# A change to a kernel

A Trainium2 kernel in raw Bass. Each change is traced through the code before it is run; then its result is given, and at the end why.

## The inputs

From the reference program:

~~~python
kernel_name = 'mk_gnn_preln_d4_gnn_r8_6fb394'
~~~

The reference program's inputs, by name, type and shape:

~~~text
x: float32 [6250, 96]
src: int32 [200000]
dst: int32 [200000]
edge_attr_32: float32 [200000, 32]
L0_gnn_W1_l: float32 [96, 96]
L0_gnn_b1: float32 [96]
L0_gnn_W1_r: float32 [96, 96]
L0_gnn_W2_l: float32 [96, 96]
L0_gnn_b2: float32 [96]
L0_gnn_W2_r: float32 [96, 96]
L1_gnn_W_self: float32 [96, 96]
L1_gnn_W_neigh: float32 [96, 96]
L1_gnn_b: float32 [96]
L2_gnn_W1_msg: float32 [96, 96]
L2_gnn_W1_edge: float32 [32, 96]
L2_gnn_W1_root: float32 [96, 96]
L2_gnn_b1: float32 [96]
L2_gnn_W2_msg: float32 [96, 96]
L2_gnn_W2_edge: float32 [32, 96]
L2_gnn_W2_root: float32 [96, 96]
L2_gnn_b2: float32 [96]
L3_gnn_W1: float32 [96, 96]
L3_gnn_b1: float32 [96]
L3_gnn_W2: float32 [96, 96]
L3_gnn_b2: float32 [96]
L3_gnn_gn1_w: float32 [96]
L3_gnn_gn1_b: float32 [96]
L3_gnn_gn1_a: float32 [96]
L3_gnn_gn2_w: float32 [96]
L3_gnn_gn2_b: float32 [96]
L3_gnn_gn2_a: float32 [96]
~~~

## The kernel

This version passes the check below. Parts that the changes do not touch are left out, as marked.

~~~python
from contextlib import ExitStack
import concourse.bass as bass
from concourse import mybir
P = 128
N, E, D, DE = 6250, 200000, 96, 32
TILES = -(-N // P)
NPAD = TILES * P
GROUP = 7
GROUPS = TILES // GROUP
HALF = 16
STEP = 2 * HALF
STEPS = -(-E // (P * STEP))
SLOTS = STEPS * STEP
TAIL = E - (P - 1) * SLOTS
MAIN, REST = 112, 15
QUAD = P // DE
BIG = 3.4028235e38
PAD_NODE = 8191
SRC_BITS = 13
WIN = 8
WINDOWS = NPAD // WIN
ROW = 32
ROWS = P * SLOTS // ROW
WIN_TILES = 3
# ... lines 25 to 30 stand in the diff
A_BUFS = 4
PARTS = 3
EPS = 1e-5
WEIGHTS = ["L0_gnn_W1_l", "L0_gnn_W1_r", "L0_gnn_W2_l", "L0_gnn_W2_r", "L1_gnn_W_self",
           "L1_gnn_W_neigh", "L2_gnn_W1_msg", "L2_gnn_W1_root", "L2_gnn_W2_msg",
           "L2_gnn_W2_root", "L3_gnn_W1", "L3_gnn_W2"]
BIASES = {"L0_gnn_W1_l": "L0_gnn_b1", "L0_gnn_W2_l": "L0_gnn_b2", "L1_gnn_W_self": "L1_gnn_b",
          "L2_gnn_W1_root": "L2_gnn_b1", "L2_gnn_W2_root": "L2_gnn_b2",
          "L3_gnn_W1": "L3_gnn_b1", "L3_gnn_W2": "L3_gnn_b2"}
NORMS = ["L3_gnn_gn1_w", "L3_gnn_gn1_b", "L3_gnn_gn1_a", "L3_gnn_gn2_w", "L3_gnn_gn2_b",
         "L3_gnn_gn2_a"]
STAGES = [
# ... lines 43 to 64 left out
    ("graphnorm", 1, "h2", "x"),
]
def numbered():
    seen = {}
    for i, s in enumerate(STAGES):
# ... lines 70 to 76 stand in the diff
    def __call__(self, ins):
# ... lines 78 to 87 stand in the diff
    return how, sum(s[2] == how for s in PASSES[:k])
def build(nc, a, out):
    f32, bf16, i32, f8 = mybir.dt.float32, mybir.dt.bfloat16, mybir.dt.int32, mybir.dt.float8e4
    ALU = mybir.AluOpType
    ACT = mybir.ActivationFunctionType
    AX = mybir.AxisListType
    with ExitStack() as ctx:
        def sb(name, shape, dt=f32):
            return ctx.enter_context(nc.sbuf_tensor(name, shape, dt))
        def sem(name):
            return ctx.enter_context(nc.semaphore(name))
# ... lines 99 to 105 stand in the diff
        h = sb("h_sb", [P, TILES, D])
        h2 = sb("h2_sb", [P, TILES, D])
        agg = sb("agg_sb", [P, TILES, D])
        tmp = sb("tmp_sb", [P, TILES, D])
        node_tile = {"x": x, "h": h, "h2": h2, "agg": agg, "agg2": tmp}
        src = sb("src_sb", [P, SLOTS + STEP], i32)
        dst_f = sb("dst_f", [P, SLOTS])
        keep = sb("keep", [P, SLOTS])
        idx_stage = sb("idx_stage", [P, 2, HALF], i32)
        keep_stage = sb("keep_stage", [P, 2, HALF])
        edge_buf = sb("edge_buf", [P, 2 * HALF * (2 * D + DE)])
# ... lines 117 to 122 left out
        eaT = sb("eaT", [P, 2, HALF // QUAD, P])
        fix_row = sb("fix_row", [P, D])
        fixed = sb("fixed", [P, D])
# ... lines 126 to 152 stand in the diff
            for v in shape[1:]:
                n *= v
            size = {f32: 4, i32: 4, bf16: 2, f8: 1}[dt]
            assert at * 4 + n * size <= TILES * D * 4 and n * size % 4 == 0
            v = tile[:, :, :].rearrange("p t f -> p (t f)")[0:shape[0], at:at + n * size // 4]
            v = v if dt == f32 else v.bitcast(dt)
            names = "abcd"[:len(shape) - 1]
            if len(names) == 1:
# ... lines 161 to 183 stand in the diff
        stat = sb("stat", [P, 2, TILES])
        prev_i = sb("prev_i", [P, 1], i32)
        col = sb("col", [P, 8])
        first_i = sb("first_i", [P, 1], i32)
        start_i = sb("start_i", [P, 1], i32)
        wide = sb("wide", [P, D])
        crossT = sb("crossT", [D, P])
# ... lines 191 to 199 left out
        ps = ctx.enter_context(nc.psum_tensor("ps", [P, 8, 512], f32))
        ps_nodeT = [ps[0:D, 2 * i:2 * i + 2, :].rearrange("p b (t n) -> p (b t) n", n=P)[:, 0:GROUP, :]
                    for i in range(2)]
        ps_out = ps[:, 4:6, :].rearrange("p b (t n) -> p (b t) n", n=P)[:, 0:GROUP, 0:D]
# ... lines 204 to 233 stand in the diff
        projected = sem("projected")
        drained = sem("drained")
# ... lines 236 to 257 left out
        eaT_ready = [sem(f"eaT_ready{i}") for i in range(2)]
        edge_ready = [sem(f"edge_ready{i}") for i in range(2)]
# ... lines 260 to 265 stand in the diff
        rows_ready = sem("rows_ready")
        win_gathered = [sem(f"win_gathered{i}") for i in range(2)]
        decoded_ready = sem("decoded_ready")
        dec_turned = sem("dec_turned")
        colsT_ready = sem("colsT_ready")
        build_hot = sem("build_hot")
        cells_ready = sem("cells_ready")
        cells_copied = sem("cells_copied")
        block_stored = sem("block_stored")
        stage_free = sem("stage_free")
# ... lines 276 to 281 left out
        a_used = [sem(f"a_used{i}") for i in range(A_BUFS)]
        acc_used = sem("acc_used")
        out_stored = sem("out_stored")
        marks = sem("marks")
        EDGE_PARTS = [(0, MAIN), (MAIN, P - 1), (P - 1, P)]
        def by_tile(v):
# ... lines 288 to 294 stand in the diff
        LAST_N = N - LAST * P
        block = ctx.enter_context(nc.Block())
        @block.sync
        def _(sp):
            def load_edges(to, v, done):
                for p0, p1 in EDGE_PARTS:
                    part = v[p0 * SLOTS:min(p1 * SLOTS, E)]
                    w = part.shape[0] // (p1 - p0)
                    sp.dma_start(to[p0:p1, 0:w], part.rearrange("(p s) -> p s", s=w)).then_inc(done, 16)
            def store_running(r, hf, q, n):
                sp.wait_ge(q["scanned"][hf], r + STEPS * n + 2)
                sp.dma_start(running_rows[:, bass.ds(r * (STEP * D) + hf * HALF * D, HALF * D)],
                             run[:, hf, :, :].rearrange("p s f -> p (s f)")).then_inc(q["stored"][hf], 16)
            def load_attributes(r, hf):
                at = bass.ds(r * (STEP * DE) + hf * HALF * DE, HALF * DE)
                for p0, p1 in EDGE_PARTS:
                    v = a["edge_attr_32"][p0 * SLOTS:p1 * SLOTS, :] if p1 < P else edge_tail
                    sp.dma_start(ea[p0:p1, hf, :, :].rearrange("p s f -> p (s f)"),
                                 v.rearrange("(p s) f -> p (s f)", s=SLOTS)[:, at]).then_inc(ea_loaded[hf], 16)
            sp.sem_inc(stage_free, 1)
            sp.wait_ge(zeroed, 1)
            for i, q in enumerate(sets.values()):
                for hf in range(2):
                    sp.dma_start(running_rows[:, (2 * i + hf) * HALF * D:(2 * i + hf + 1) * HALF * D],
                                 run[:, hf, :, :].rearrange("p s f -> p (s f)")).then_inc(q["stored"][hf], 16)
            load_edges(dst_i, a["dst"], dst_loaded)
# ... lines 321 to 329 stand in the diff
                         ).then_inc(loaded, 16)
            for i, name in enumerate(WEIGHTS):
                sp.dma_start(w_all[0:D, i, :], a[name]).then_inc(loaded, 16)
                if name in BIASES:
                    sp.dma_start(w_all[D:D + 1, i, :], a[BIASES[name]].unsqueeze(0)).then_inc(loaded, 16)
            for i, name in enumerate(("L2_gnn_W1_edge", "L2_gnn_W2_edge")):
                for q in range(QUAD):
# ... lines 337 to 359 stand in the diff
                if stage[0] != "edges":
                    continue
                how, n = place(k)
                q = sets[how]
                if how == "sum":
                    with sp.If(dense):
                        with sp.Fori(0, GROUPS) as r:
                            for b in range(GROUP):
                                uses = len(range(b % A_BUFS, GROUP, A_BUFS))
                                sp.wait_ge(a_used[b % A_BUFS], r * uses + uses * GROUPS * n + b // A_BUFS + 1)
# ... lines 370 to 378 left out
                else:
# ... lines 380 to 383 left out
                    with sp.Fori(0, STEPS - 1) as r:
                        for hf in range(2):
                            store_running(r, hf, q, n)
                            sp.wait_ge(ea_turned[hf], r + STEPS * n + 1)
                            load_attributes(r + 1, hf)
                    for hf in range(2):
                        store_running(STEPS - 1, hf, q, n)
            sp.wait_ge(stage_done, len(STAGES))
            sp.dma_start(by_tile(out[0:LAST * P, :]), x[:, 0:LAST, :]).then_inc(out_stored, 16)
            sp.dma_start(out[LAST * P:N, :], x[0:LAST_N, LAST, :]).then_inc(out_stored, 16)
# ... lines 394 to 422 stand in the diff
                        pool.wait_ge(q["table_stored"], 16 * (n + 1))
                        pool.wait_ge(q["idx_ready"][hf], r + (STEPS + 1) * n + 1)
                        pool.wait_ge(q["scanned"][hf], r + STEPS * n + 1)
                        pool.sem_inc(marks, 1)
                        for s in range(HALF):
                            gather(msg[:, hf, s, :], table, idx_stage[:, hf, s:s + 1], q["gathered"][n][hf])
                for hf in range(2):
                    pool.wait_ge(q["stored"][hf], 16 * STEPS * (n + 1) + 16)
# ... lines 431 to 448 left out
        @block.scalar
        def _(act):
# ... lines 451 to 470 stand in the diff
                if stage[0] in ("norm", "graphnorm"):
                    roots += 1
# ... lines 473 to 475 left out
                elif stage[0] == "project":
                    n = len(stage[1])
                    with act.Fori(0, GROUPS) as r:
                        act.wait_ge(transposed, r + GROUPS * k + 1)
                        for j, (name, _) in enumerate(stage[1]):
                            last = act.copy(node_stage[:, j, :, :],
                                            node_tile[name][:, bass.ds(r * GROUP, GROUP), :])
                        last.then_inc(staged, 1)
                        act.wait_ge(transposed, r + GROUPS * k + 2)
                        act.wait_ge(projected, r + GROUPS * k + 1)
                        for j in range(n):
                            last = act.copy(nodeT[0:D, j, :, :], ps_nodeT[j])
                        last.then_inc(lhs_ready, 1)
                elif stage[0] == "edges" and stage[2] == "max":
                    m = place(k)[1]
                    with act.Fori(0, STEPS) as r:
                        for hf in range(2):
                            act.wait_ge(ea_turned[hf], r + STEPS * m + 1)
                            act.wait_ge(edge_ready[hf], r + STEPS * m + 1)
# ... lines 495 to 539 stand in the diff
            dense = pe.value_load(ok_i[0:1, 0:1], min_val=0, max_val=1)
            def dense_pass(n):
                pe.wait_ge(parts_ready, n + 1)
                with pe.Fori(0, GROUPS) as r:
                    for b in range(GROUP):
# ... lines 545 to 548 left out
                        pe.sem_inc(marks, 1)
                        for t in range(TILES):
                            last = pe.matmul(ps[:, b, 0:PARTS * D], a_buf[:, buf, t, :],
# ... lines 552 to 560 left out
            for i, k, stage in numbered():
# ... lines 562 to 583 left out
                elif stage[0] == "edges":
# ... lines 585 to 590 left out
                    else:
                        with pe.Fori(0, STEPS) as r:
                            for hf in range(2):
# ... lines 594 to 602 left out
                                for g in range(HALF // QUAD):
                                    last = pe.matmul(ps_edge[:, g, :], eaT[:, hf, g, :],
# ... lines 605 to 609 left out
        def _(dve):
# ... lines 611 to 613 left out
            for s in (drained, edge_used, *sets["sum"]["scanned"], *sets["max"]["scanned"]):
                dve.sem_inc(s, 1)
            dve.sem_inc(acc_used, GROUP)
            dve.sem_inc(build_hot, 1)
            def end_stage(ins, i):
                ins.then_inc(stage_done, 1)
                dve.wait_ge(stage_done, i + 1)
            def over_tiles(v):
# ... lines 622 to 630 stand in the diff
            dve.wait_ge(ready, 1)
# ... lines 632 to 645 stand in the diff
            chain(dve.tensor_copy(prev_f, prev_i[:, :]))
            chain(dve.tensor_tensor(join, dst_f[:, 0:1], prev_f, ALU.is_equal))
            chain(dve.tensor_tensor(full, dst_f[:, 0:1], dst_f[:, SLOTS - 1:SLOTS], ALU.is_equal))
            chain(dve.tensor_tensor(cross, join, full, ALU.mult))
            chain(dve.tensor_scalar(scratch, dst_f[:, :], dst_f[:, 0:1], None, ALU.is_equal, ALU.add,
                                    accum_out=first_n))
            chain(dve.tensor_tensor(first_f, start_f, first_n, ALU.add))
# ... lines 653 to 701 stand in the diff
                key = win_keys[:, par, :]
                chain(dve.tensor_scalar(d, key, SRC_BITS, None, ALU.logical_shift_right))
                chain(dve.tensor_scalar(t, key, 7, 63, ALU.logical_shift_right, ALU.bitwise_and))
                if g >= 2:
                    dve.wait_ge(dec_turned, g - 1)
                chain(dve.scalar_tensor_tensor(out=decoded[:, par, 0, :], in0=d, scalar=float(TILES), in1=t,
# ... lines 708 to 735 stand in the diff
            dve.tensor_scalar(ok_i[:, :], ps_bad, 0.0, None, ALU.is_equal).then_inc(ok_ready, 1)
            dve.wait_ge(ok_ready, 1)
# ... lines 738 to 910 left out
~~~

## The check

Each version is built for the chip and then run in the instruction-level simulator with its race detector on. The run must end, and the outputs must be finite and agree with the reference within bounds. A version can fail by a data race, a semaphore race, a deadlock, NaN or inf, wrong values, a read of memory that it has not written, or a refusal by the build. The simulator fills memory that was never written with NaN and refuses most reads of bytes that still belong to an earlier tile.

## Change 1, to the kernel above

~~~diff
--- before.py
+++ after.py
@@ -25,6 +25,7 @@
 WIN_ROWS = WIN_TILES * P // ROW
 WIN_GROUP = 112
 WIN_GROUPS = WINDOWS // WIN_GROUP
+WIN_BLOCKS = TILES // WIN_GROUPS
 QUARTER = 4
 CELLS = WIN * TILES
 MAX_COUNT = 16.0
@@ -70,7 +71,7 @@
         yield i, seen.get(s[0], 0), s
         seen[s[0]] = seen.get(s[0], 0) + 1
 PASSES = [s for s in STAGES if s[0] == "edges"]
-LOADS = 3 + 4 + len(WEIGHTS) + len(BIASES) + 2 * QUAD + len(NORMS)
+LOADS = 2 + len(WEIGHTS) + len(BIASES) + 2 * QUAD + len(NORMS)
 class Chain:
     def __init__(self, engine, sem):
         self.engine, self.sem, self.n, self.reg, self.per = engine, sem, 0, None, 0
@@ -78,10 +79,11 @@
         self.n += 1
         ins.then_inc(self.sem, 1)
         self.engine.wait_ge(self.sem, self.n if self.reg is None else self.reg * self.per + self.n)
-    def enter(self, reg, per):
-        self.reg, self.per, self.at = reg, per, self.n
+    def enter(self, reg, per, first=0):
+        self.reg, self.per, self.at, self.first = reg, per, self.n, first
+        self.n -= first * per
     def leave(self, trips):
-        assert self.n == self.at + self.per
+        assert self.n == self.at + self.per - self.first * self.per
         self.n, self.reg = self.at + self.per * trips, None
 def place(k):
     how = PASSES[k][2]
@@ -99,7 +101,8 @@
         table = nc.dram_tensor("table", (NPAD, D), f32, kind="Internal").ap()
         running = nc.dram_tensor("running", (P * SLOTS, D), f32, kind="Internal").ap()
         keys = nc.dram_tensor("keys", (ROWS, ROW), i32, kind="Internal").ap()
-        starts = nc.dram_tensor("starts", (NPAD + WIN,), i32, kind="Internal").ap()
+        sample_rows = nc.dram_tensor("sample_rows", (P, SLOTS // ROW), f32, kind="Internal").ap()
+        starts = nc.dram_tensor("starts", (NPAD + 1,), f32, kind="Internal").ap()
         adjacency = nc.dram_tensor("adjacency", (TILES, P, TILES * P // 2), bf16, kind="Internal").ap()
         edge_tail = nc.dram_tensor("edge_tail", (SLOTS, DE), f32, kind="Internal").ap()
         x = sb("x_sb", [P, TILES, D])
@@ -126,27 +129,30 @@
         chainT = sb("chainT", [D, P + 1])
         ident = sb("ident", [P, P])
         ones = sb("ones", [P, P])
-        upto = sb("upto", [P, P])
         iota_i = sb("iota_i", [P, P], i32)
         iota_b = sb("iota_b", [P, P], bf16)
-        zeros_b = sb("zeros_b", [P, P], bf16)
         over = sb("over", [P, 4 * TILES])
         neg_max = sb("neg_max", [P, 1])
         bad = sb("bad", [P, 2])
         ok_i = sb("ok_i", [P, 1], i32)
         edges_i = sb("edges_i", [1, 1], i32)
         win_i = sb("win_i", [WIN_GROUP, WIN_GROUPS], i32)
-        start_w = sb("start_w", [WIN_GROUP, WIN_GROUPS], i32)
-        next_w = sb("next_w", [WIN_GROUP, WIN_GROUPS], i32)
-        row_w = sb("row_w", [WIN_GROUP, WIN_GROUPS], i32)
+        v_w = sb("v_w", [WIN_GROUP, WIN_GROUPS])
+        v_n = sb("v_n", [P, TILES])
+        node_i = sb("node_i", [P, TILES], i32)
+        samples = sb("samples", [P, TILES])
+        firsts = sb("firsts", [P, P])
+        find_w = [sb(f"find_w{i}", [WIN_GROUP, WIN_GROUPS]) for i in range(2)]
+        find_n = [sb(f"find_n{i}", [P, TILES]) for i in range(2)]
+        idx_w = sb("idx_w", [WIN_GROUP, WIN_GROUPS], i32)
+        idx_n = sb("idx_n", [P, TILES], i32)
         need_w = sb("need_w", [WIN_GROUP, WIN_GROUPS])
         base_w = sb("base_w", [WIN_GROUP, WIN_GROUPS])
         ramp = sb("ramp", [WIN_GROUP, WIN_GROUPS, WIN_ROWS], i32)
-        row_f = sb("row_f", [WIN_GROUP, WIN_GROUPS])
         ramp_f = sb("ramp_f", [WIN_GROUP, WIN_GROUPS, WIN_ROWS])
         rows_w = sb("rows_w", [WIN_GROUP, WIN_GROUPS, WIN_ROWS], i32)
         cols = sb("cols", [P, 2, WIN_TILES, P // WIN])
-        start_n = sb("start_n", [P, TILES], i32)
+        start_n = sb("start_n", [P, TILES])
         iota_c = sb("iota_c", [P, CELLS], mybir.dt.int16)
         def inside(tile, at, shape, dt):
             n = 1
@@ -161,23 +167,23 @@
                 return v
             return v.rearrange(f"p ({' '.join(names)}) -> p {' '.join(names)}",
                                **{c: m for c, m in zip(names, shape[1:])})
-        dst_lo = inside(h2, 0, [P, SLOTS], bf16)
-        dst_hi = inside(h2, SLOTS // 2, [P, SLOTS], bf16)
-        key_i = inside(h2, SLOTS, [P, SLOTS], i32)
-        lo_hot = inside(agg, 0, [P, 2, HALF, P], bf16)
-        hi_hot = inside(agg, HALF * P, [P, 2, HALF, TILES], bf16)
-        win_keys = inside(h, 0, [WIN_GROUP, 2, WIN_TILES * P], i32)
-        win_tmp = inside(h, 2 * WIN_TILES * P, [WIN_GROUP, 2, WIN_TILES * P], i32)
-        decoded = inside(agg, 0, [WIN_GROUP, 2, 2, WIN_TILES * P], f32)
+        part_i = inside(agg, 0, [P, SLOTS], i32)
+        key_i = inside(h2, 0, [P, SLOTS], i32)
+        near_w = inside(agg, SLOTS, [WIN_GROUP, WIN_GROUPS, P], f32)
+        samples_w = inside(agg, SLOTS + WIN_GROUPS * P, [WIN_GROUP, WIN_GROUPS, SLOTS // ROW], f32)
+        keys_w = inside(agg, 2 * SLOTS, [WIN_GROUP, WIN_GROUPS, ROW], i32)
+        near_n = inside(tmp, SLOTS, [P, TILES, P], bf16)
+        samples_n = inside(x, 0, [P, TILES, SLOTS // ROW], f32)
+        keys_n = inside(x, TILES * TILES, [P, TILES, ROW], i32)
+        a_stage = inside(h, 0, [P, TILES, P], f8)
+        win_keys = inside(h, SLOTS, [WIN_GROUP, 2, WIN_TILES * P], i32)
+        win_tmp = inside(h, SLOTS + 2 * WIN_TILES * P, [WIN_GROUP, 2, WIN_TILES * P], i32)
+        decoded = inside(h, SLOTS + 4 * WIN_TILES * P, [WIN_GROUP, 2, 2, WIN_TILES * P], f32)
         colsT = inside(h2, 0, [P, 2, WIN_TILES, WINDOWS], f32)
         cell_hot = inside(tmp, 0, [P, 2, QUARTER * WIN_TILES, CELLS], bf16)
         low_hot = inside(agg, 0, [P, 2, QUARTER * WIN_TILES, P], bf16)
-        a_stage = inside(h, 0, [P, TILES, P], f8)
         junk = inside(agg, QUARTER * WIN_TILES * P, [P, 2, QUARTER * CELLS], f32)
         count = sb("count", [P, TILES])
-        total = sb("total", [P, TILES])
-        before = sb("before", [P, TILES])
-        end_f = sb("end_f", [P, TILES])
         end_i = sb("end_i", [P, TILES], i32)
         some = sb("some", [P, TILES])
         mean_scale = sb("mean_scale", [P, TILES])
@@ -204,30 +210,26 @@
         ps_outw = ps[:, 4:6, :].rearrange("p b (t n) -> p (b t) n", n=P)
         ps_eaT = [ps[:, i, :].rearrange("p (q n) -> p q n", n=P) for i in range(2)]
         ps_edge = ps[:, 2:6, 0:QUAD * D]
-        ps_dec = ps[:, 0:4, 0:WIN_TILES * WIN_GROUP].rearrange("p (b v) (k n) -> p b v k n", v=2, n=WIN_GROUP)
+        ps_dec = ps[:, 0:2 * WIN_TILES, CELLS:CELLS + WIN_GROUP].rearrange("p (v k) n -> p v k n", v=2)
         ps_cells = ps[:, :, 0:CELLS].rearrange("p (b w) c -> p b w c", b=2)
-        ps_acc = ps[:, 0:2, 0:PARTS * D]
         ps_bad = ps[:, 7, 0:1]
-        ps_count = ps[:, 6, 0:TILES]
-        ps_cum = ps[:, 6, 64:64 + TILES]
-        ps_tot = ps[:, 6, 128:128 + TILES]
+        ps_firsts = ps[:, 6, 0:P]
         ps_lastT = ps[0:D, 7, 0:P]
         ps_carry = ps[:, 7, 128:128 + D]
         ps_stat = ps[:, 7, 256:256 + D]
         stage_done = sem("stage_done")
         dve_done = sem("dve_done")
         loaded = sem("loaded")
+        src_loaded = sem("src_loaded")
+        x_loaded = sem("x_loaded")
+        nodes_found = sem("nodes_found")
         dst_loaded = sem("dst_loaded")
         zeroed = sem("zeroed")
         ready = sem("constants_ready")
         pool_made = sem("pool_made")
-        hot_ready = sem("hot_ready")
-        hot_used = sem("hot_used")
-        count_ready = sem("count_ready")
-        count_copied = sem("count_copied")
-        cum_ready = sem("cum_ready")
         wide_ready = sem("wide_ready")
         wideT_ready = sem("wideT_ready")
+        crossT_copied = sem("crossT_copied")
         staged = sem("staged")
         transposed = sem("transposed")
         lhs_ready = sem("lhs_ready")
@@ -260,6 +262,10 @@
         edge_used = sem("edge_used")
         keys_made = sem("keys_made")
         keys_stored = sem("keys_stored")
+        firsts_wide = sem("firsts_wide")
+        firsts_turned = sem("firsts_turned")
+        find_ready = sem("find_ready")
+        found = [sem(f"found{i}") for i in range(4)]
         starts_made = sem("starts_made")
         starts_stored = sem("starts_stored")
         starts_loaded = sem("starts_loaded")
@@ -288,7 +294,6 @@
             return v.rearrange("(t p) f -> p t f", p=P)
         running_rows = running.rearrange("(p s) f -> p (s f)", p=P)
         dst_i = tmp[:, :, :].bitcast(i32).rearrange("p t f -> p (t f)")[:, 0:SLOTS]
-        part_i = agg[:, :, :].bitcast(i32).rearrange("p t f -> p (t f)")[:, 0:SLOTS]
         scratch = h[:, :, :].rearrange("p t f -> p (t f)")[:, 0:SLOTS]
         valid, prev_f, join, full, cross, first_n, first_f, start_f = (col[:, i:i + 1] for i in range(8))
         LAST = TILES - 1
@@ -321,9 +326,10 @@
             with nc.allow_non_contiguous_dma(reason="one word for each partition"):
                 sp.dma_start(prev_i[1:P, :], a["dst"][SLOTS - 1:(P - 1) * SLOTS:SLOTS].unsqueeze(1)
                              ).then_inc(dst_loaded, 16)
-            load_edges(src, a["src"], loaded)
-            sp.dma_start(x[:, 0:LAST, :], by_tile(a["x"][0:LAST * P, :])).then_inc(loaded, 16)
-            sp.dma_start(x[0:LAST_N, LAST, :], a["x"][LAST * P:N, :]).then_inc(loaded, 16)
+            load_edges(src, a["src"], src_loaded)
+            sp.wait_ge(keys_made, 1)
+            sp.dma_start(keys.rearrange("(p r) c -> p (r c)", p=P), key_i).then_inc(keys_stored, 16)
+            sp.dma_start(sample_rows, samples[:, :]).then_inc(keys_stored, 16)
             sp.dma_start(edge_tail[0:TAIL, :], a["edge_attr_32"][E - TAIL:E, :]).then_inc(loaded, 16)
             sp.dma_start(edge_tail[TAIL:SLOTS, :].rearrange("(p q) f -> p (q f)", p=64),
                          run[0:64, :, :, :].rearrange("p a s f -> p (a s f)")[:, 0:(SLOTS - TAIL) * DE // 64]
@@ -337,23 +343,23 @@
                     sp.dma_start(w_edge[q * DE:(q + 1) * DE, i, q, :], a[name]).then_inc(loaded, 16)
             for i, name in enumerate(NORMS):
                 sp.dma_start(norm_p[:, i, :], a[name].unsqueeze(0).to_broadcast([P, D])).then_inc(loaded, 16)
-            sp.wait_ge(keys_made, 1)
-            sp.dma_start(keys.rearrange("(p r) c -> p (r c)", p=P), key_i).then_inc(keys_stored, 16)
+            def store_blocks(first, end):
+                with sp.Fori(first, end) as r:
+                    sp.wait_ge(cells_copied, r * 4 + 4 + 2)
+                    sp.sem_inc(marks, 1)
+                    sp.dma_start(adjacency[bass.ds(r, 1), :, :].rearrange("a p n -> (a p) n"),
+                                 a_stage.rearrange("p t n -> p (t n)").bitcast(bf16)).then_inc(block_stored, 16)
+                    sp.wait_ge(block_stored, r * 16 + 16)
+                    sp.sem_inc(stage_free, 1)
+            store_blocks(0, 5 * WIN_BLOCKS)
             sp.wait_ge(starts_made, 1)
             with nc.allow_non_contiguous_dma(reason="single words: one for each node"):
-                sp.dma_start(starts[0:NPAD].rearrange("(t p) -> p t", p=P), start_n[:, :]).then_inc(starts_stored, 16)
-                sp.dma_start(starts[NPAD:NPAD + 1].unsqueeze(0), edges_i[:, :]).then_inc(starts_stored, 16)
+                sp.dma_start(starts[1:NPAD + 1].rearrange("(t p) -> p t", p=P), find_n[1][:, :]
+                             ).then_inc(starts_stored, 16)
+                sp.dma_start(starts[0:1].unsqueeze(0), keep[0:1, 0:1]).then_inc(starts_stored, 16)
                 sp.wait_ge(starts_stored, 32)
-                for to, first in ((start_w, 0), (next_w, WIN)):
-                    sp.dma_start(to[:, :], starts[first:first + NPAD].rearrange("(g w e) -> w g e", w=WIN_GROUP, e=WIN)
-                                 [:, :, 0]).then_inc(starts_loaded, 16)
-            with sp.Fori(0, TILES) as r:
-                sp.wait_ge(cells_copied, r * 4 + 4 + 2)
-                sp.sem_inc(marks, 1)
-                sp.dma_start(adjacency[bass.ds(r, 1), :, :].rearrange("a p n -> (a p) n"),
-                             a_stage.rearrange("p t n -> p (t n)").bitcast(bf16)).then_inc(block_stored, 16)
-                sp.wait_ge(block_stored, r * 16 + 16)
-                sp.sem_inc(stage_free, 1)
+                sp.dma_start(start_n[:, :], starts[0:NPAD].rearrange("(t p) -> p t", p=P)).then_inc(starts_loaded, 16)
+            store_blocks(5 * WIN_BLOCKS, TILES)
             sp.wait_ge(ok_ready, 1)
             dense = sp.value_load(ok_i[0:1, 0:1], min_val=0, max_val=1)
             for i, k, stage in numbered():
@@ -394,29 +400,38 @@
             sp.wait_ge(out_stored, 32)
         @block.gpsimd
         def _(pool):
-            pool.memset(ident[:, :], 0.0)
-            pool.memset(upto[:, :], 1.0).then_inc(pool_made, 1)
+            pool.memset(ident[:, :], 0.0).then_inc(pool_made, 1)
             pool.wait_ge(pool_made, 1)
             pool.affine_select(out=ident[:, :], in_=ident[:, :], compare_op=ALU.not_equal, fill=1.0,
                                base=0, pattern=[[-1, P]], channel_multiplier=1)
-            pool.affine_select(out=upto[:, :], in_=upto[:, :], compare_op=ALU.is_ge, fill=0.0,
-                               base=0, pattern=[[1, P]], channel_multiplier=-1)
             pool.iota(iota_i[:, :], pattern=[[1, P]], base=0, channel_multiplier=0)
             pool.iota(iota_c[:, :], pattern=[[1, CELLS]], base=0, channel_multiplier=0)
             pool.iota(win_i[:, :], pattern=[[WIN_GROUP, WIN_GROUPS]], base=0, channel_multiplier=1)
             pool.iota(ramp[:, :, :], pattern=[[0, WIN_GROUPS], [1, WIN_ROWS]], base=0, channel_multiplier=0)
+            pool.iota(node_i[:, :], pattern=[[P, TILES]], base=1, channel_multiplier=1)
             pool.iota(start_i[:, :], pattern=[[0, 1]], base=0, channel_multiplier=SLOTS).then_inc(ready, 1)
             def gather(to, frm, idx, done):
                 pool.indirect_dma_start(to, None, frm, bass.IndirectOffsetOnAxis(ap=idx, axis=0)
                                         ).then_inc(done, 16)
+            pool.wait_ge(keys_stored, 32)
+            for i, (to, frm, idx) in enumerate(((samples_w, sample_rows, idx_w), (keys_w, keys, idx_w))):
+                pool.wait_ge(find_ready, i + 1)
+                for g in range(WIN_GROUPS):
+                    gather(to[:, g, :], frm, idx[:, g:g + 1], found[i])
             pool.wait_ge(rows_ready, 1)
-            pool.wait_ge(keys_stored, 16)
             for g in range(WIN_GROUPS):
                 if g >= 2:
                     pool.wait_ge(decoded_ready, g - 1)
                 for row in range(WIN_ROWS):
                     gather(win_keys[:, g % 2, row * ROW:(row + 1) * ROW], keys, rows_w[:, g, row:row + 1],
                            win_gathered[g % 2])
+            for i, (to, frm) in enumerate(((samples_n, sample_rows), (keys_n, keys))):
+                pool.wait_ge(find_ready, i + 3)
+                for t in range(TILES):
+                    gather(to[:, t, :], frm, idx_n[:, t:t + 1], found[i + 2])
+            pool.wait_ge(nodes_found, 1)
+            pool.dma_start(x[:, 0:LAST, :], by_tile(a["x"][0:LAST * P, :])).then_inc(x_loaded, 16)
+            pool.dma_start(x[0:LAST_N, LAST, :], a["x"][LAST * P:N, :]).then_inc(x_loaded, 16)
             def edge_pass(q, n):
                 with pool.Fori(0, STEPS) as r:
                     for hf in range(2):
@@ -451,20 +466,23 @@
             for s in (lhs_ready, *eaT_ready):
                 act.sem_inc(s, 1)
             act.sem_inc(cells_copied, 2)
+            def copy_keys(g):
+                act.wait_ge(dec_turned, g + 1)
+                act.copy(colsT[:, :, :, g * WIN_GROUP:(g + 1) * WIN_GROUP], ps_dec).then_inc(colsT_ready, 1)
+            copy_keys(0)
             for g in range(WIN_GROUPS):
-                act.wait_ge(dec_turned, g + 1)
-                act.copy(colsT[:, :, :, g * WIN_GROUP:(g + 1) * WIN_GROUP], ps_dec[:, g % 2, :, :, :]
-                         ).then_inc(colsT_ready, 1)
-            with act.Fori(0, TILES) as r:
-                act.wait_ge(stage_free, r + 1)
-                for c in range(4):
-                    cells = ps_cells[:, c % 2, :, :]
-                    act.wait_ge(cells_ready, r * 4 + c + 3)
-                    act.activation(junk[:, c % 2, :].rearrange("p (w c) -> p w c", c=CELLS), cells, ACT.Relu,
-                                   bias=neg_max[:, :], accum_out=over[:, bass.ds(r * 4 + c, 1)])
-                    act.copy(a_stage[:, :, c * 32:(c + 1) * 32].rearrange("p t (w d) -> p w d t", d=WIN),
-                             cells.rearrange("p w (d t) -> p w d t", t=TILES), saturate=False
-                             ).then_inc(cells_copied, 1)
+                if g + 1 < WIN_GROUPS:
+                    copy_keys(g + 1)
+                with act.Fori(g * WIN_BLOCKS, (g + 1) * WIN_BLOCKS) as r:
+                    act.wait_ge(stage_free, r + 1)
+                    for c in range(4):
+                        cells = ps_cells[:, c % 2, :, :]
+                        act.wait_ge(cells_ready, r * 4 + c + 3)
+                        act.activation(junk[:, c % 2, :].rearrange("p (w c) -> p w c", c=CELLS), cells, ACT.Relu,
+                                       bias=neg_max[:, :], accum_out=over[:, bass.ds(r * 4 + c, 1)])
+                        act.copy(a_stage[:, :, c * 32:(c + 1) * 32].rearrange("p t (w d) -> p w d t", d=WIN),
+                                 cells.rearrange("p w (d t) -> p w d t", t=TILES), saturate=False
+                                 ).then_inc(cells_copied, 1)
             roots = 0
             for i, k, stage in numbered():
                 act.wait_ge(stage_done, i)
@@ -495,45 +513,40 @@
                             act.copy(eaT[:, hf, :, :], ps_eaT[hf]).then_inc(eaT_ready[hf], 1)
         @block.tensor
         def _(pe):
-            for s in (transposed, projected, hot_used, *edge_ready, *a_used):
+            for s in (transposed, projected, *edge_ready, *a_used):
                 pe.sem_inc(s, 1)
             pe.sem_inc(cells_ready, 2)
             pe.wait_ge(ready, 1)
             pe.wait_ge(zeroed, 1)
-            pe.matmul(ps_count, zeros_b[:, :], zeros_b[:, 0:TILES], start=True, stop=False)
-            with pe.Fori(0, STEPS) as r:
-                for hf in range(2):
-                    pe.wait_ge(hot_ready, r * 2 + hf + 1)
-                    for s in range(HALF):
-                        last = pe.matmul(ps_count, lo_hot[:, hf, s, :], hi_hot[:, hf, s, :],
-                                         start=False, stop=False)
-                    last.then_inc(hot_used, 1)
-            pe.matmul(ps_count, zeros_b[:, :], zeros_b[:, 0:TILES], start=False, stop=True).then_inc(count_ready, 1)
-            pe.wait_ge(count_copied, 1)
-            pe.matmul(ps_cum, upto[:, :], count[:, :], start=True, stop=True)
-            pe.matmul(ps_tot, ones[:, :], count[:, :], start=True, stop=True).then_inc(cum_ready, 1)
+            pe.wait_ge(firsts_wide, 1)
+            pe.transpose(ps_firsts, firsts[:, :], ident[:, :]).then_inc(firsts_turned, 1)
             pe.wait_ge(wide_ready, 1)
             pe.transpose(ps_lastT, wide[:, :], ident[:, :]).then_inc(wideT_ready, 1)
-            for g in range(WIN_GROUPS):
+            def turn_keys(g):
                 pe.wait_ge(decoded_ready, g + 1)
-                if g >= 2:
-                    pe.wait_ge(colsT_ready, g - 1)
+                if g:
+                    pe.wait_ge(colsT_ready, g)
+                else:
+                    pe.wait_ge(crossT_copied, 1)
                 for v in range(2):
                     for j in range(WIN_TILES):
-                        last = pe.transpose(ps_dec[:, g % 2, v, j, :], decoded[:, g % 2, v, j * P:(j + 1) * P],
+                        last = pe.transpose(ps_dec[:, v, j, :], decoded[:, g % 2, v, j * P:(j + 1) * P],
                                             ident[0:WIN_GROUP, 0:WIN_GROUP])
                 last.then_inc(dec_turned, 1)
-            pe.wait_ge(colsT_ready, WIN_GROUPS)
-            with pe.Fori(0, TILES) as r:
-                for c in range(4):
-                    pe.wait_ge(build_hot, r * 4 + c + 2)
-                    pe.wait_ge(cells_copied, r * 4 + c + 1)
-                    for w in range(QUARTER):
-                        for j in range(WIN_TILES):
-                            m = j * QUARTER + w
-                            last = pe.matmul(ps_cells[:, c % 2, w, :], low_hot[:, c % 2, m, :],
-                                             cell_hot[:, c % 2, m, :], start=(j == 0), stop=(j == WIN_TILES - 1))
-                    last.then_inc(cells_ready, 1)
+            turn_keys(0)
+            for g in range(WIN_GROUPS):
+                if g + 1 < WIN_GROUPS:
+                    turn_keys(g + 1)
+                with pe.Fori(g * WIN_BLOCKS, (g + 1) * WIN_BLOCKS) as r:
+                    for c in range(4):
+                        pe.wait_ge(build_hot, r * 4 + c + 2)
+                        pe.wait_ge(cells_copied, r * 4 + c + 1)
+                        for w in range(QUARTER):
+                            for j in range(WIN_TILES):
+                                m = j * QUARTER + w
+                                last = pe.matmul(ps_cells[:, c % 2, w, :], low_hot[:, c % 2, m, :],
+                                                 cell_hot[:, c % 2, m, :], start=(j == 0), stop=(j == WIN_TILES - 1))
+                        last.then_inc(cells_ready, 1)
             pe.wait_ge(bad_ready, 1)
             pe.matmul(ps_bad, ones[:, :], bad[:, 0:1], start=True, stop=True).then_inc(bad_summed, 1)
             pe.wait_ge(ok_ready, 1)
@@ -622,9 +635,9 @@
                 return v.unsqueeze(1).to_broadcast([P, TILES, D])
             def over_features(v):
                 return v.unsqueeze(2).to_broadcast([P, TILES, D])
-            for v, value in ((src, 0), (dst_i, PAD_NODE), (prev_i, -1), (zeros_b, 0.0), (ones, 1.0),
+            for v, value in ((src, 0), (dst_i, PAD_NODE), (prev_i, -1), (ones, 1.0),
                              (w_edge, 0.0), (w_all[D:D + 1, :, :], 0.0), (nodeT[D:D + 1, :, :, :], 1.0),
-                             (chainT[:, 0:1], 0.0), (edge_buf, 0.0), (bad, 0.0), (neg_max, -MAX_COUNT), (edges_i, E), (x[:, LAST, :], 0.0), (keep[:, 0:1], 0.0)):
+                             (chainT[:, 0:1], 0.0), (edge_buf, 0.0), (bad, 0.0), (neg_max, -MAX_COUNT), (keep[:, 0:1], 0.0)):
                 last = dve.memset(v if isinstance(v, bass.AP) else v[tuple(slice(None) for _ in v.shape)], value)
             last.then_inc(zeroed, 1)
             dve.wait_ge(zeroed, 1)
@@ -632,14 +645,47 @@
             chain(dve.tensor_copy(iota_b[:, :], iota_i[:, :]))
             dve.wait_ge(dst_loaded, 64)
             chain(dve.tensor_copy(dst_f[:, :], dst_i))
-            dve.wait_ge(loaded, 16 * LOADS)
+            dve.tensor_copy(firsts[:, :], dst_f[:, 0:1].to_broadcast([P, P])).then_inc(firsts_wide, 1)
+            dve.tensor_copy(samples[:, :], dst_f[:, 0:SLOTS:ROW])
+            dve.wait_ge(src_loaded, 48)
             chain(dve.tensor_scalar(part_i, dst_i, SRC_BITS, None, ALU.logical_shift_left))
             dve.tensor_tensor(key_i, part_i, src[:, 0:SLOTS], ALU.bitwise_or).then_inc(keys_made, 1)
-            dve.wait_ge(keys_made, 1)
-            chain(dve.tensor_scalar(part_i, dst_i, 7, None, ALU.arith_shift_right))
-            chain(dve.tensor_copy(dst_hi[:, :], part_i))
-            chain(dve.tensor_scalar(part_i, dst_i, P - 1, None, ALU.bitwise_and))
-            chain(dve.tensor_copy(dst_lo[:, :], part_i))
+            def below(near, table_row, v, rows):
+                shape = [near.shape[0], near.shape[1], near.shape[2]]
+                chain(dve.tensor_tensor(near, table_row, v.unsqueeze(2).to_broadcast(shape), ALU.is_lt))
+                chain(dve.tensor_reduce(rows, near, AX.X, ALU.add))
+            def find_partition(v, near, find):
+                n, g = v.shape[0], v.shape[1]
+                below(near, firsts[0:n, :].unsqueeze(1).to_broadcast([n, g, P]), v, find[0][:, :])
+                chain(dve.tensor_scalar(find[0][:, :], find[0][:, :], -1.0, 0.0, ALU.add, ALU.max))
+            def find_row(v, rows, find, idx):
+                below(rows, rows, v, find[1][:, :])
+                chain(dve.tensor_scalar(find[1][:, :], find[1][:, :], -1.0, 0.0, ALU.add, ALU.max))
+                chain(dve.scalar_tensor_tensor(out=find[0][:, :], in0=find[0][:, :], scalar=float(SLOTS // ROW),
+                                               in1=find[1][:, :], op0=ALU.mult, op1=ALU.add))
+                dve.tensor_copy(idx[:, :], find[0][:, :]).then_inc(find_ready, 1)
+            def count_below(v, rows_i, near, find):
+                chain(dve.tensor_scalar(rows_i, rows_i, SRC_BITS, None, ALU.logical_shift_right))
+                below(near, rows_i, v, find[1][:, :])
+            chain(dve.tensor_scalar(v_w[:, :], win_i[:, :], float(WIN), None, ALU.mult))
+            chain(dve.tensor_copy(v_n[:, :], node_i[:, :]))
+            dve.wait_ge(firsts_turned, 1)
+            chain(dve.tensor_copy(firsts[:, :], ps_firsts))
+            find_partition(v_w[:, :], near_w, find_w)
+            dve.tensor_copy(idx_w[:, :], find_w[0][:, :]).then_inc(find_ready, 1)
+            find_partition(v_n[:, :], near_n, find_n)
+            dve.wait_ge(found[0], 16 * WIN_GROUPS)
+            find_row(v_w[:, :], samples_w, find_w, idx_w)
+            chain(dve.tensor_copy(ramp_f[:, :, :], ramp[:, :, :]))
+            chain(dve.tensor_scalar(base_w[:, :], win_i[:, :], -float(CELLS), None, ALU.mult))
+            dve.wait_ge(found[1], 16 * WIN_GROUPS)
+            count_below(v_w[:, :], keys_w, near_w[:, :, 0:ROW], find_w)
+            chain(dve.tensor_scalar(find_w[1][:, :], find_w[1][:, :], float(ROW), None, ALU.is_ge))
+            chain(dve.tensor_tensor(find_w[0][:, :], find_w[0][:, :], find_w[1][:, :], ALU.add))
+            dve.tensor_tensor(rows_w[:, :, :], ramp_f[:, :, :],
+                              find_w[0][:, :].unsqueeze(2).to_broadcast([WIN_GROUP, WIN_GROUPS, WIN_ROWS]), ALU.add
+                              ).then_inc(rows_ready, 1)
+            dve.tensor_copy(idx_n[:, :], find_n[0][:, :]).then_inc(find_ready, 1)
             chain(dve.tensor_tensor(keep[:, 1:SLOTS], dst_f[:, 1:SLOTS], dst_f[:, 0:SLOTS - 1], ALU.is_equal))
             chain(dve.tensor_copy(start_f, start_i[:, :]))
             chain(dve.tensor_scalar(valid, start_f, float(LAST_N * SLOTS), None, ALU.is_lt))
@@ -653,49 +699,9 @@
             chain(dve.tensor_scalar(first_f, first_f, -1.0, None, ALU.add))
             chain(dve.tensor_copy(first_i[:, :], first_f))
             dve.tensor_copy(wide[:, :], cross.to_broadcast([P, D])).then_inc(wide_ready, 1)
-            with dve.Fori(0, STEPS) as r:
-                for hf in range(2):
-                    at = bass.ds(r * STEP + hf * HALF, HALF)
-                    if hf == 0:
-                        dve.wait_ge(hot_used, r * 2 + 1)
-                    dve.tensor_tensor(lo_hot[:, hf, :, :], iota_b[:, :].unsqueeze(1).to_broadcast([P, HALF, P]),
-                                      dst_lo[:, at].unsqueeze(2).to_broadcast([P, HALF, P]), ALU.is_equal)
-                    dve.tensor_tensor(hi_hot[:, hf, :, :],
-                                      iota_b[:, 0:TILES].unsqueeze(1).to_broadcast([P, HALF, TILES]),
-                                      dst_hi[:, at].unsqueeze(2).to_broadcast([P, HALF, TILES]), ALU.is_equal
-                                      ).then_inc(hot_ready, 1)
-            dve.wait_ge(count_ready, 1)
-            dve.tensor_copy(count[:, :], ps_count).then_inc(count_copied, 1)
-            dve.wait_ge(count_copied, 1)
-            dve.wait_ge(cum_ready, 1)
-            chain(dve.tensor_copy(total[:, :], ps_tot))
-            chain(dve.tensor_tensor_scan(before[:, :], ones[:, 0:TILES], total[:, :], 0.0, ALU.mult, ALU.add))
-            chain(dve.tensor_tensor(before[:, :], before[:, :], total[:, :], ALU.subtract))
-            chain(dve.tensor_tensor(end_f[:, :], before[:, :], ps_cum, ALU.add))
-            chain(dve.tensor_scalar(end_f[:, :], end_f[:, :], -1.0, 0.0, ALU.add, ALU.max))
-            chain(dve.tensor_copy(end_i[:, :], end_f[:, :]))
-            chain(dve.tensor_scalar(some[:, :], count[:, :], 0.0, None, ALU.is_gt))
-            chain(dve.tensor_scalar(mean_scale[:, :], count[:, :], 1.0, None, ALU.max))
-            chain(dve.reciprocal(mean_scale[:, :], mean_scale[:, :]))
-            chain(dve.tensor_tensor(mean_scale[:, :], mean_scale[:, :], some[:, :], ALU.mult))
             dve.wait_ge(wideT_ready, 1)
-            chain(dve.tensor_copy(crossT[:, :], ps_lastT))
-            chain(dve.tensor_tensor(before[:, :], before[:, :], ps_cum, ALU.add))
-            chain(dve.tensor_tensor(before[:, :], before[:, :], count[:, :], ALU.subtract))
-            dve.tensor_copy(start_n[:, :], before[:, :]).then_inc(starts_made, 1)
-            dve.wait_ge(starts_loaded, 32)
-            chain(dve.tensor_scalar(row_w[:, :], start_w[:, :], 5, None, ALU.arith_shift_right))
-            chain(dve.tensor_copy(row_f[:, :], row_w[:, :]))
-            chain(dve.tensor_copy(ramp_f[:, :, :], ramp[:, :, :]))
-            dve.tensor_tensor(rows_w[:, :, :], ramp_f[:, :, :],
-                              row_f[:, :].unsqueeze(2).to_broadcast([WIN_GROUP, WIN_GROUPS, WIN_ROWS]), ALU.add
-                              ).then_inc(rows_ready, 1)
-            chain(dve.scalar_tensor_tensor(out=need_w[:, :], in0=row_w[:, :], scalar=-float(ROW), in1=next_w[:, :],
-                                           op0=ALU.mult, op1=ALU.add))
-            chain(dve.tensor_scalar(need_w[:, :], need_w[:, :], float(WIN_TILES * P), None, ALU.is_gt))
-            chain(dve.tensor_reduce(bad[0:WIN_GROUP, 0:1], need_w[:, :], AX.X, ALU.max))
-            chain(dve.tensor_scalar(base_w[:, :], win_i[:, :], -float(CELLS), None, ALU.mult))
-            for g in range(WIN_GROUPS):
+            dve.tensor_copy(crossT[:, :], ps_lastT).then_inc(crossT_copied, 1)
+            def decode(g):
                 par = g % 2
                 d, t = win_tmp[:, 0, :], win_tmp[:, 1, :]
                 dve.wait_ge(win_gathered[par], 16 * WIN_ROWS * (g // 2 + 1))
@@ -708,28 +714,55 @@
                                                op0=ALU.mult, op1=ALU.add))
                 chain(dve.tensor_scalar(decoded[:, par, 0, :], decoded[:, par, 0, :], base_w[:, g:g + 1], None,
                                         ALU.add))
+                chain(dve.tensor_scalar(need_w[:, g:g + 1], decoded[:, par, 0, WIN_TILES * P - 1:WIN_TILES * P],
+                                        float(CELLS), None, ALU.is_lt))
                 chain(dve.tensor_scalar(d, key, P - 1, None, ALU.bitwise_and))
                 dve.tensor_copy(decoded[:, par, 1, :], d).then_inc(decoded_ready, 1)
                 dve.wait_ge(decoded_ready, g + 1)
-            dve.wait_ge(colsT_ready, WIN_GROUPS)
-            with dve.Fori(0, TILES) as r:
-                chain.enter(r, 1)
-                dve.wait_ge(build_hot, r * 4 + 1)
-                chain(dve.tensor_copy(cols[:, :, :, :], colsT[:, :, :, bass.ds(r * (P // WIN), P // WIN)]))
-                for c in range(4):
-                    dve.wait_ge(cells_ready, r * 4 + c + 1)
-                    for j in range(WIN_TILES):
-                        for w in range(QUARTER):
-                            dve.tensor_scalar(cell_hot[:, c % 2, j * QUARTER + w, :], iota_c[:, :],
-                                              cols[:, 0, j, c * QUARTER + w:c * QUARTER + w + 1], None, ALU.is_equal)
-                    dve.tensor_tensor(
-                        low_hot[:, c % 2, :, :].rearrange("p (j w) n -> p j w n", w=QUARTER),
-                        iota_b[:, :].unsqueeze(1).unsqueeze(1).to_broadcast([P, WIN_TILES, QUARTER, P]),
-                        cols[:, 1, :, c * QUARTER:(c + 1) * QUARTER].unsqueeze(3)
-                        .to_broadcast([P, WIN_TILES, QUARTER, P]), ALU.is_equal).then_inc(build_hot, 1)
-                chain.leave(TILES)
+            decode(0)
+            for g in range(WIN_GROUPS):
+                if g + 1 < WIN_GROUPS:
+                    decode(g + 1)
+                dve.wait_ge(colsT_ready, g + 1)
+                with dve.Fori(g * WIN_BLOCKS, (g + 1) * WIN_BLOCKS) as r:
+                    chain.enter(r, 1, g * WIN_BLOCKS)
+                    dve.wait_ge(build_hot, r * 4 + 1)
+                    chain(dve.tensor_copy(cols[:, :, :, :], colsT[:, :, :, bass.ds(r * (P // WIN), P // WIN)]))
+                    for c in range(4):
+                        dve.wait_ge(cells_ready, r * 4 + c + 1)
+                        for j in range(WIN_TILES):
+                            for w in range(QUARTER):
+                                dve.tensor_scalar(cell_hot[:, c % 2, j * QUARTER + w, :], iota_c[:, :],
+                                                  cols[:, 0, j, c * QUARTER + w:c * QUARTER + w + 1], None, ALU.is_equal)
+                        dve.tensor_tensor(
+                            low_hot[:, c % 2, :, :].rearrange("p (j w) n -> p j w n", w=QUARTER),
+                            iota_b[:, :].unsqueeze(1).unsqueeze(1).to_broadcast([P, WIN_TILES, QUARTER, P]),
+                            cols[:, 1, :, c * QUARTER:(c + 1) * QUARTER].unsqueeze(3)
+                            .to_broadcast([P, WIN_TILES, QUARTER, P]), ALU.is_equal).then_inc(build_hot, 1)
+                    chain.leave(WIN_BLOCKS)
+                if g == 2:
+                    dve.wait_ge(found[2], 16 * TILES)
+                    find_row(v_n[:, :], samples_n, find_n, idx_n)
+                if g == 3:
+                    dve.wait_ge(found[3], 16 * TILES)
+                    count_below(v_n[:, :], keys_n, samples_n[:, :, 0:ROW], find_n)
+                    dve.scalar_tensor_tensor(out=find_n[1][:, :], in0=find_n[0][:, :], scalar=float(ROW),
+                                             in1=find_n[1][:, :], op0=ALU.mult, op1=ALU.add).then_inc(starts_made, 1)
+                    dve.wait_ge(starts_made, 1)
+                    dve.memset(x[:, LAST, :], 0.0).then_inc(nodes_found, 1)
+                    chain(dve.tensor_scalar(find_n[0][:, :], find_n[1][:, :], -1.0, 0.0, ALU.add, ALU.max))
+                    chain(dve.tensor_copy(end_i[:, :], find_n[0][:, :]))
+            dve.wait_ge(starts_loaded, 16)
+            chain(dve.tensor_tensor(count[:, :], find_n[1][:, :], start_n[:, :], ALU.subtract))
+            chain(dve.tensor_scalar(some[:, :], count[:, :], 0.0, None, ALU.is_gt))
+            chain(dve.tensor_scalar(mean_scale[:, :], count[:, :], 1.0, None, ALU.max))
+            chain(dve.reciprocal(mean_scale[:, :], mean_scale[:, :]))
+            chain(dve.tensor_tensor(mean_scale[:, :], mean_scale[:, :], some[:, :], ALU.mult))
+            dve.wait_ge(loaded, 16 * LOADS)
+            dve.wait_ge(x_loaded, 32)
             dve.wait_ge(cells_copied, 4 * TILES + 2)
             dve.wait_ge(block_stored, 16 * TILES)
+            chain(dve.tensor_reduce(bad[0:WIN_GROUP, 0:1], need_w[:, :], AX.X, ALU.max))
             chain(dve.tensor_reduce(bad[:, 1:2], over[:, :], AX.X, ALU.max))
             dve.tensor_tensor(bad[:, 0:1], bad[:, 0:1], bad[:, 1:2], ALU.max).then_inc(bad_ready, 1)
             dve.wait_ge(bad_summed, 1)
~~~

### Trace

**Step 1. The hunks in order.**
- Constants: `WIN_BLOCKS = TILES // WIN_GROUPS`; `LOADS` loses 5.
- `Chain.enter` gains `first`.
- DRAM: `sample_rows` is added; `starts` becomes f32 with NPAD+1 words.
- SBUF: `upto`, `zeros_b`, `start_w`, `next_w`, `row_w`, `row_f`, `total`, `before`, `end_f` go; `v_w`, `v_n`, `samples`, `firsts`, `find_*`, `idx_*` come.
- Overlays in `agg`, `h`, `h2`, `tmp`, `x` are laid out anew.
- PSUM: `ps_dec` moves to banks 0-5, columns 392-503; `ps_firsts` is in bank 6.
- Semaphores: `src_loaded`, `x_loaded`, `nodes_found`, `crossT_copied`, `firsts_*`, `find_ready`, `found[0..3]`.
- sync: keys are stored early; the block store is split at block 35 around the `starts` transfers.
- gpsimd: sample and key gathers for windows, then window rows, then nodes, then the x load.
- scalar and tensor: key turning is interleaved with seven block loops.
- vector: the one-hot counting becomes a search; `decode(g + 1)` is interleaved, and node searches follow the loops for g=2 and g=3.

**Step 2. Constants.** TILES = 49, NPAD = 6272, SLOTS = 1568, WINDOWS = 784, WIN_GROUPS = 7, WIN_BLOCKS = 7, SLOTS/ROW = 49, CELLS = 392, WIN_ROWS = 12. The old `LOADS` term 3+4 counted three src parts, two x parts and two `edge_tail` parts. The first five now signal `src_loaded` (48) and `x_loaded` (32), leaving 2, which matches.

**Step 3. Does the chain count survive a loop that starts at 7g?** With n = A before g=1, `enter(r, 1, 7)` gives A-7, and the call makes A-6. At r=7 the wait is 7 + A - 6 = A+1; at r=13 it is A+7. `leave(7)` asserts A-6 == A+1-7 and sets A+7. The numbers agree.

**Step 4. Do the overlays collide?** In floats per partition:
- `h`: `a_stage` 0-1568, `win_keys` to 2336, `win_tmp` to 3104, `decoded` to 4640, under 4704. Blocks can be staged while later keys decode.
- `x`: `samples_n` 0-2401, `keys_n` to 3969. The memset of `x[:, LAST, :]` covers 4608-4704, and the x load waits for `nodes_found`, which follows `dve.wait_ge(starts_made, 1)`.
- `agg`: `near_w` 1568-2464, `samples_w` to 2807, `keys_w` 3136-3360. `junk` starts at 1536, but is first written after a build that follows the window search.
- `h2`: `key_i` is overwritten by `colsT` only after `pool.wait_ge(keys_stored, 32)` and the gathers behind it.

No bytes are shared while both owners are live.

**Step 5. Is the search arithmetic right?** The last first-slot below v selects a partition, the last sample below v selects a row, and `find[0] * 49 + find[1]` is the key row. A count of 32 moves the window to the next row, so the row equals the old start shifted right by 5. Windows past the last node get row 200000/32 = 6250, and 6250+11 = 6261 is below 6272. For nodes v = node+1, so the result is the end, stored from `starts[1]`, with zero from `keep[0:1, 0:1]`. The values are exact in fp32.

**Step 6. Does PSUM sharing hold?** `ps_dec` uses columns 392-503, disjoint from `ps_cells` 0-391. The banks are common, however. After block 6, `turn_keys(2)` waits for `decoded_ready` 3 and `colsT_ready` 2. At global cell step 27 the tensor engine waited for `cells_copied` 28, which with the initial 2 means copies 0-25. Scalar reads of step 26 (banks 0-3) and step 27 (banks 4-7) may therefore still run while transposes write banks 0-5. The Trainium skill's PSUM page calls two engines on one bank and quadrant a collision even at disjoint columns. No printed wait closes this. It depends on timing: the decode takes several vector operations while the copies drain. It remains a possible fault.

**Step 7. Window gathers against decodes.** The gpsimd loop holds `if g >= 2: pool.wait_ge(decoded_ready, g - 1)`. So g=2 needs 1, g=3 needs 2, g=4 needs 3, g=5 needs 4, and g=6 needs 5. On vector, `decode(0)` makes 1, and loop g=0 runs `decode(1)`, making 2. Loop g=1 makes 3. Loop g=2 runs `decode(3)`, making 4. Value 5 comes from `decode(4)`, at the head of loop g=3.

**Step 8. What stands between value 4 and value 5?** After the blocks of g=2, vector executes `dve.wait_ge(found[2], 16 * TILES)`, which is 784. `found[2]` is raised only by `gather(to[:, t, :], frm, idx_n[:, t:t + 1], found[i + 2])` with i=0. In gpsimd's program order that line follows the whole window loop, g=6 included. Gpsimd therefore sits at g=6 waiting for `decoded_ready` 5, with 4 posted, and issues none of the node gathers. Vector sits waiting for 784 with 0 posted.

**Step 9. Can another increment release either side?** `decoded_ready` is raised only in `decode`. Vector's initial increments printed name `drained`, `edge_used`, the `scanned` ones, `acc_used` and `build_hot`. Vector's own `wait_ge(decoded_ready, g + 1)` also counts from zero. Vector lines 611 to 613 are left out, but they precede this code and were in the version where those counts began at zero. `find_ready` does not help: value 3 is posted after `rows_ready`, yet gpsimd has not reached its wait. The cycle is closed: gpsimd needs `decode(4)`, which needs `found[2]`, which needs gpsimd beyond g=6.

**Step 10. Do earlier parts reach this point?** `find_ready` 1 and 2 match the first two gather sets, and `found[0]` and `found[1]` reach 112. `turn_keys(0)` has `crossT_copied`. For blocks 0-20, sync's `store_blocks(0, 35)` stores each block and raises `stage_free`, needing nothing from the node search. On sync, `starts_made` is first waited for after block 34. The first 21 blocks can run.

**Step 11. Remaining places.** `idx_n` is rewritten only after `found[2]`. `count` would be read after `starts_loaded` 16. Neither is reached. The new vector operands are SBUF or a single PSUM input, and the gathers use SBUF and DRAM, so no build refusal appears.

**Step 12. Weighing.** The bank sharing of step 6 can be met from the end of the first group on, but only on some timings. The cycle of steps 7-9 holds on every schedule, since it follows from program order and exact counts. The forecast is that the kernel stops after block 20, with vector waiting for `found[2]` and gpsimd for `decoded_ready` 5.

Verdict before the run: it deadlocks (chance of passing: 3 in 100).

### Result

The version failed with a data race.

~~~text
PsumBankConflict: PSUM bank conflict (core 0): PE WRITE(ps) and the earlier Activation READ(ps) both use PSUM bank 0, partitions 0-31, and nothing orders them: the earlier instruction is Activation instruction #2 and engine PE is only synchronized with Activation instructions through #1.
Prior Instruction I-3337 : ACT TensorCopy wait:S[dec_turned]>=2 out=[dt.float32@h2_sb_set+112:[[4704, 128], [784, 6], [1, 112]]] in=[dt.float32@ps_set+392:[[4096, 128], [512, 6], [1, 112]]]  update:S[colsT_ready]++1
Current Instruction I-4051 :  PE Matmult wait:S[cells_copied]>=R[PE_tmp_4048] out=[dt.float32@ps_set:[[4096, 128], [1, 392]]] in=[dt.bfloat16@tmp_sb_set:[[9408, 128], [1, 392]], dt.bfloat16@agg_sb_set:[[9408, 128], [1, 128]]] start_tensor_calc=True stop_tensor_calc=False tile_size=(128, 128) tile_position=(0, 0) 
~~~

## Trying a fix

The message gives a read by Activation instruction #2, I-3337, columns 392 on of six banks after `dec_turned` 2: `copy_keys(1)`. PE's I-4051 writes columns 0-391 of bank 0 after a wait on `cells_copied`: the first block matmul. Removing `pe.wait_ge(colsT_ready, WIN_GROUPS)` set it off: `turn_keys(1)` waits only for `colsT_ready` 1, and the two initial `cells_copied` let the block loop start before copy 2 ends. PE needs `colsT_ready` g+2 before each group's matmuls. Step 6 found the opposite side: before turning new keys PE needs every earlier cell copy, `cells_copied` 28g+2. Both waits fit around `turn_keys(g + 1)` and keep the shared banks. The deadlock of steps 7-9 stands behind this race; moving the node searches to g 3 and 4 puts `decode(4)` before the `found[2]` wait and leaves the gather order alone.

~~~diff
--- before.py
+++ after.py
@@ -537,5 +537,7 @@
             for g in range(WIN_GROUPS):
                 if g + 1 < WIN_GROUPS:
+                    pe.wait_ge(cells_copied, 4 * WIN_BLOCKS * g + 2)
                     turn_keys(g + 1)
+                    pe.wait_ge(colsT_ready, g + 2)
                 with pe.Fori(g * WIN_BLOCKS, (g + 1) * WIN_BLOCKS) as r:
                     for c in range(4):
@@ -741,8 +743,8 @@
                             .to_broadcast([P, WIN_TILES, QUARTER, P]), ALU.is_equal).then_inc(build_hot, 1)
                     chain.leave(WIN_BLOCKS)
-                if g == 2:
+                if g == 3:
                     dve.wait_ge(found[2], 16 * TILES)
                     find_row(v_n[:, :], samples_n, find_n, idx_n)
-                if g == 3:
+                if g == 4:
                     dve.wait_ge(found[3], 16 * TILES)
                     count_below(v_n[:, :], keys_n, samples_n[:, :, 0:ROW], find_n)
~~~

Both directions between key copies and cell matmuls are now ordered. At g=6 no keys are turned, and `colsT_ready` 7 was awaited at g=5. After group 3 `decoded_ready` is 5, so gpsimd passes its last window and reaches the node gathers. `starts_made` follows block 34, exactly where `store_blocks(0, 5 * WIN_BLOCKS)` ends, so no block waits on it. The remaining risk is a further race in the new overlays or in left-out lines. Chance of passing: 77 in 100.

The patched version passed the check.

The pass confirms that the printed waits order both directions and that the program ends; it was not run on a chip. The patch cures both faults and keeps the interleaving and the shared banks. It gives up turning new keys beside earlier cell copies, and runs `find_row` and `count_below` for the nodes one group later. No run tested the `cells_copied` wait or the moved searches alone. "`colsT_ready` g+2 before each group's matmuls" is false for g=6: there 7 suffices. "So no block waits on it" holds for blocks 0 to 34 only: sync stores block 35 after its wait for `starts_made`, which vector raises before it builds that block.

## Why change 1 failed

The deciding rule is the one the message applies, and the Trainium skill's PSUM page gives it too: different engines may not use one bank and quadrant at once, whatever the columns. The chip raises `PSUM_COLLISION` and may return wrong data if they overlap. Before the change, all key copies ended before the single block loop. The vector work before `build_hot` 2 likely lets the copy finish first (not run on a chip).

The trace in hindsight. Step 6 stated the right bank rule but tested only `turn_keys(2)` against earlier cell copies. No step tested the reverse pair, block 0's matmul against `copy_keys(1)`. The removed full wait on `colsT_ready` stands in the diff and was never listed; asking which count orders `copy_keys(1)` before block 0 would have shown the gap.

Step 10's "The first 21 blocks can run" and step 12's forecast of a stop after block 20 are therefore false under the check, which stops at the first cell matmul of block 0. Step 12 ranked "possible" bank sharing below a later deadlock, although the order is missing on every schedule. Its "from the end of the first group on" holds for step 6's own pair only; the reported pair comes earlier.

Step 6's own pair is a second real gap: 28 minus 2 proves only 26 copies. The patched version waits for 30 before `turn_keys(2)`.

The cycle of steps 7-9 recounts correctly: 4 posted, 5 needed. The race stopped the run before it could show. The patched version lacks it, since `if g == 3:` follows `decode(4)`, which posts 5.

To carry over. When a change interleaves phases that had one full wait between them and share PSUM banks, pair each engine's accesses in both directions, by bank and quadrant and not by column. Name the semaphore count that orders each pair, starting with the first trip, where initial increments satisfy waits.
